# A change to a kernel

A Trainium2 kernel in raw Bass. Each change is traced through the code before it is run; then its result is given, and at the end why.

## The kernel

This version passes the check below. Parts that the changes do not touch are left out, as marked.

~~~python
import concourse.bass as bass
from concourse import mybir
from contextlib import ExitStack
I32 = mybir.dt.int32
F32 = mybir.dt.float32
BF16 = mybir.dt.bfloat16
ALU = mybir.AluOpType
ACT = mybir.ActivationFunctionType
AX = mybir.AxisListType
DVE_ONLY = (mybir.EngineType.DVE,)
POOL_ONLY = (mybir.EngineType.Pool,)
PE_ONLY = (mybir.EngineType.PE,)
P = 128
C = 64
# ... lines 15 to 24 left out
SG = 8
PAIRS = SG // 2
CLAMPED = "clamped to the nodes' blocks where it is made"
class Dims:
    def __init__(self, nodes, edges):
# ... lines 30 to 32 left out
        self.T1 = -(-edges // (P * 2 * SG)) * 2 * SG
        self.last_cols = edges - (P - 1) * self.T1
# ... lines 35 to 40 left out
        self.NG = -(-((chunks + self.blocks * (P - 1)) // P) // BODY) * BODY
        self.NCH = self.NG * P
        assert self.T1 * P - edges <= DUMP
# ... lines 44 to 76 left out
def sort_edges(nc, sem, counts, D, K, dram, A, Al, krow, KB, fills, fills32):
    T1, NB, NT, NGC, E = D.T1, D.NB, D.NT, D.NG, D.E
    NG = T1 // SG
# ... lines 80 to 82 left out
    with ExitStack() as ctx:
# ... lines 84 to 87 left out
        keyi = sb("keyi", [P, 2, T1], I32)
        parti = sb("parti", [P, T1], I32)
        keyf = sb("keyf", [P, 4, T1 + SG], F32)
        hilo = sb("hilo", [P, NG + 1, 2, 2, SG], BF16)
        w1 = sb("w1", [P, SG + T1], F32)
# ... lines 93 to 96 left out
        rowb = sb("rowb", [P, 2, 2, SG, P], F32)
# ... lines 98 to 124 left out
        ea = sb("ea", [P, 2, SG, C], F32)
        ea16 = sb("ea16", [P, 2, SG, 16], F32)
# ... lines 127 to 147 left out
        with nc.Block() as block:
            @block.sync
            def _(sp):
                sp.wait_ge(s_ph, 1)
                for k, name in ((0, "dst"), (1, "src")):
                    n = (P - 1) * T1
                    sp.dma_start(keyi[0:P - 1, k, :], dram[name][0:n].rearrange("(p t) -> p t", t=T1)).then_inc(s_key, 16)
                    sp.dma_start(keyi[P - 1:P, k, 0:D.last_cols], dram[name][n:E].rearrange("(p t) -> p t", p=1)).then_inc(s_key, 16)
                n = (P - 1) * T1
                ew = dram["edge_weight1"].rearrange("e one -> (e one)")
                sp.dma_start(w1[0:P - 1, SG:SG + T1], ew[0:n].rearrange("(p t) -> p t", t=T1)).then_inc(s_par, 16)
                sp.dma_start(w1[P - 1:P, SG:SG + D.last_cols], ew[n:E].rearrange("(p t) -> p t", p=1)).then_inc(s_par, 16)
                sp.wait_ge(s_wz, 1)
                for w, name in ((w1d, "L0_gnn_W_fc1"), (w2d, "L0_gnn_W_fc2"), (w3d, "L0_gnn_W_fc3")):
                    for h in range(2):
                        sp.dma_start(w[h * C:(h + 1) * C, h * C:(h + 1) * C], dram[name]).then_inc(s_par, 16)
                for c, name in ((0, "L0_gnn_b_fc1"), (1, "L0_gnn_b_fc2")):
                    for h in range(2):
                        sp.dma_start(bb[h * C:(h + 1) * C, c:c + 1], dram[name].rearrange("(c o) -> c o", o=1)).then_inc(s_par, 16)
                for j in range(SG):
                    sp.dma_start(b3[0:1, j * C:(j + 1) * C], dram["L0_gnn_b_fc3"].rearrange("(o c) -> o c", o=1)).then_inc(s_par, 16)
                sp.dma_start(a16[:, :], dram["L3_gnn_a"][2 * C:2 * C + 16, :].rearrange("c o -> o c").to_broadcast([P, 16])).then_inc(s_par, 16)
                sp.wait_ge(s_par, 16 * 21)
            @block.gpsimd
            def _(pool):
# ... lines 173 to 189 left out
                for q, at in ((0, D.PHANTOM), (1, (NB - 1) * P + NB - 1)):
                    nc.gpsimd.affine_select(out=notph[:, q, :], in_=K.ones[:, :], compare_op=ALU.not_equal, fill=0.0,
                                            base=-at, pattern=[[1, P]], channel_multiplier=P).then_inc(s_tri, 1)
# ... lines 193 to 195 left out
            def _(dve):
# ... lines 197 to 199 left out
                nc.vector.memset(keyf[:, :, T1:T1 + SG], 0.0)
# ... lines 201 to 208 left out
                for k in range(2):
                    nc.vector.tensor_copy(keyf[:, 1 + k, 0:T1], keyi[:, k, :])
                    step(dve, nc.vector.tensor_single_scalar(parti[:, :], keyi[:, k, :], 7, ALU.arith_shift_right))
                    step(dve, nc.vector.tensor_copy(hilo[:, 0:NG, k, 0, :], grouped(parti[:, :])))
                    if k == 0:
                        step(dve, nc.vector.tensor_single_scalar(keyf[:, 0, 0:T1], keyf[:, 1, 0:T1], 0.0, ALU.mult))
                        step(dve, nc.vector.scalar_tensor_tensor(grouped(keyf[:, 0, 0:T1]), hilo[:, 0:NG, 0, 0, :], float(P),
                                                                 grouped(keyf[:, 0, 0:T1]), ALU.mult, ALU.add))
                    else:
                        step(dve, nc.vector.tensor_tensor(grouped(keyf[:, 0, 0:T1]), grouped(keyf[:, 0, 0:T1]),
# ... lines 219 to 221 left out
                step(dve, nc.vector.tensor_copy(keyf[:, 3, 0:T1], parti[:, :]))
        s_oh, s_h = sem("hist_onehot"), sem("hist_added")
        s_kt, s_kco, s_kst = sem("key_rows_turned"), sem("key_rows_copied"), [sem(f"key_rows_stored{u}") for u in range(2)]
        kchunks = [(c, min(P, T1 - c)) for c in range(0, T1, P)]
        with ExitStack() as pctx:
# ... lines 227 to 232 left out
            with nc.Block() as block:
                @block.sync
                def _(sp):
                    for k in range(2):
                        for q, (c, w) in enumerate(kchunks):
                            n = k * len(kchunks) + q
                            sp.wait_ge(s_kco, n + 1)
                            sp.dma_start(krow[k, c:c + w, :], krsb[0:w, n % 2, :]).then_inc(s_kst[n % 2], 16)
# ... lines 241 to 261 left out
                def _(dve):
                    dve.sem_inc(s_h, 2)
# ... lines 264 to 301 left out
                @block.vector
                def _(dve):
                    for k, src, q in ((0, hps[0][:, 0, :], 0), (1, hps[0][:, 1, :], 1), (2, hps[1][:, 0, :], 0)):
                        step(dve, nc.vector.tensor_tensor(hist[:, k, :], src, notph[:, q, :], ALU.mult))
                    step(dve, nc.vector.tensor_single_scalar(nchi[:, :], hist[:, 1, :], float(SLOTS - 1), ALU.add))
                    step(dve, nc.vector.tensor_single_scalar(nchi[:, :], nchi[:, :], 2, ALU.arith_shift_right))
                    step(dve, nc.vector.tensor_copy(nch[:, :], nchi[:, :]))
                    nc.vector.tensor_reduce(rows[:, 0:1], hist[:, 0, :], AX.X, ALU.add).then_inc(s_nc, 1)
                    step(dve, nc.vector.tensor_reduce(rows[:, 1:2], nch[:, :], AX.X, ALU.add))
                    dve.wait_ge(s_nt, 1)
                    step(dve, nc.vector.tensor_copy(nchT[:, :], nps[:, :]))
                    step(dve, nc.vector.tensor_reduce(rows[:, 2:3], nchT[:, :], AX.X, ALU.add))
                    step(dve, nc.vector.tensor_single_scalar(rowi[:, :], rows[:, :], float(P - 1), ALU.add))
                    step(dve, nc.vector.tensor_single_scalar(rowi[:, :], rowi[:, :], 7, ALU.arith_shift_right))
                    nc.vector.tensor_copy(rows[:, :], rowi[:, :]).then_inc(s_d, 1)
                    dve.wait_ge(s_tp, 1)
                    step(dve, nc.vector.tensor_copy(ts[:, :], tps[:, :]))
                    for k, of in ((0, hist[:, 0, :]), (1, nch[:, :]), (2, nchT[:, :])):
                        step(dve, nc.vector.tensor_tensor_scan(base[:, k, :], K.ones[:, :], of, 0.0, ALU.mult, ALU.add))
                        step(dve, nc.vector.tensor_tensor(base[:, k, :], base[:, k, :], of, ALU.subtract))
                        step(dve, nc.vector.tensor_single_scalar(tmp[:, 0:1], ts[:, k:k + 1], float(P), ALU.mult))
                        step(dve, nc.vector.tensor_scalar(base[:, k, :], base[:, k, :], tmp[:, 0:1], None, ALU.add))
                    nc.vector.tensor_copy(tmp[:, 0:1], tmp[:, 0:1]).then_inc(s_nc, 1)
                    dve.wait_ge(s_nt, 2)
                    step(dve, nc.vector.tensor_tensor(dlf[:, :], base[:, 2, :], nps[:, :], ALU.subtract))
                    for part in range(3):
                        step(dve, nc.vector.tensor_copy(K.dl3[:, :, part], dlf[:, :]))
                        if part < 2:
                            step(dve, nc.vector.tensor_tensor(dlf[:, :], dlf[:, :], K.dl3[:, :, part], ALU.subtract))
                    step(dve, nc.vector.tensor_single_scalar(base[:, 1, :], base[:, 1, :], float(SLOTS), ALU.mult))
                    for k, dump in ((0, A_rows), (1, Al_rows)):
                        step(dve, nc.vector.tensor_tensor(base[:, k, :], base[:, k, :], notph[:, k, :], ALU.mult))
                        step(dve, nc.vector.tensor_scalar(tmp[:, :], notph[:, k, :], -float(dump), float(dump), ALU.mult, ALU.add))
                        step(dve, nc.vector.tensor_tensor(base[:, k, :], base[:, k, :], tmp[:, :], ALU.add))
                    for n, (k, c, w) in enumerate(pieces):
                        into = (K.first[:, 0, :], K.cfirst[:, :], bfirst[:, :])[k]
                        row = (K.blk[0:1, 0, :], K.cblk[0:1, 0, :], K.cblk[0:1, 1, :])[k]
                        if c == 0:
                            wait(dve, s_bp, n)
                            nc.vector.tensor_scalar(ge[:, 0:widths[k]], tcol[:, 0:widths[k]], ts[:, k:k + 1], None, ALU.is_ge).then_inc(s_ge, 1)
                        dve.wait_ge(s_bp, n + 1)
                        step(dve, nc.vector.tensor_scalar(into[:, c:c + w], bps[:, 0:w], -1.0, float((NB, D.blocks, D.blocks)[k] - 1), ALU.add, ALU.min))
                        nc.vector.tensor_copy(row[:, c:c + w], into[0:1, c:c + w]).then_inc(s_bc, 1)
                    dve.wait_ge(s_bc, len(pieces))
                    step(dve, nc.vector.tensor_single_scalar(K.first[:, 0, :], K.first[:, 0, :], float(P), ALU.mult))
                    step(dve, nc.vector.tensor_single_scalar(K.cfirst[:, :], K.cfirst[:, :], float(P), ALU.mult))
                    dve.wait_ge(s_dp, 1)
                    step(dve, nc.vector.tensor_copy(K.deg[:, :, :], dps[:, :, 0:NB]))
                @block.tensor
                def _(pe):
                    pe.wait_ge(s_nc, 1)
                    nc.tensor.transpose(nps[:, :], nch[:, :], K.ident[:, :]).then_inc(s_nt, 1)
                    pe.wait_ge(s_d, 1)
                    nc.tensor.matmul(tps[:, :], triU[:, :], rows[:, :], start=True, stop=True).then_inc(s_tp, 1)
                    for k in range(2):
                        m = nc.tensor.transpose(dps[:, k, :], hist[:, 2 * k, :], K.ident[:, :])
                    m.then_inc(s_dp, 1)
                    pe.wait_ge(s_nc, 2)
                    nc.tensor.transpose(nps[:, :], base[:, 1, :], K.ident[:, :]).then_inc(s_nt, 1)
                    for n, (k, c, w) in enumerate(pieces):
                        pe.wait_ge(s_ge, k + 1)
                        wait(pe, s_bc, n)
                        nc.tensor.matmul(bps[:, 0:w], K.ones[:, :], ge[:, c:c + w], start=True, stop=True).then_inc(s_bp, 1)
        look = [ps(f"look{i}", [P, 2, P]) for i in range(4)]
        cps = ps("cps", [P, 2, P])
        otp = ps("otp", [P, SG, P], BF16)
        xps = [ps(f"xps{u}", [P, 512]) for u in range(2)]
        s_ea = [sem(f"edge_attr_loaded{u}") for u in range(2)]
        s_rb = [sem(f"key_rows_loaded{u}") for u in range(2)]
        s_one, s_kc = sem("sort_onehot"), sem("key_columns")
        s_ot, s_oc = sem("onehot_turned"), sem("onehot_copied")
        s_get, s_upd, s_cs = sem("counters_read"), sem("counters_added"), sem("counters_copied")
        s_pick = sem("slots_picked")
        s_pos = sem("slots_ready")
        s_free = sem("record_slots_free")
        s_xt, s_xc, s_m1, s_h1, s_m2, s_h2, s_m3 = (sem("attr_turned"), sem("attr_copied"), sem("fc1_done"), sem("silu1_done"),
                                                    sem("fc2_done"), sem("silu2_done"), sem("fc3_done"))
        s_p16, s_rec = sem("edge_term_products"), sem("records_ready")
        s_sc = [sem(f"scattered{u}") for u in range(2)]
        NK = len(parts)
# ... lines 382 to 424 stand in the diff
                    onehot[:, u, k, h, half:half + SG // 2, :], bcast(K.iotab[:, :], 1, [P, SG // 2, P]),
                    bcast(hilo[:, bass.ds(g, 1), k, h, half:half + SG // 2].rearrange("p o t -> p (o t)"), 2, [P, SG // 2, P]),
                    ALU.is_equal).then_inc(s_one, 1)
            @block.vector
            def _(dve):
                def weights(g, u):
                    v = 1 - u
                    dve.wait_ge(s_m3, g + 1)
                    nc.vector.tensor_tensor(rec[:, v, :, 0:C], xps[v][:, :].rearrange("p (t c) -> p t c", c=C),
                                            bcast(w1[:, bass.ds(g * SG, SG)], 2, [P, SG, C]), ALU.mult).then_inc(s_rec, 1)
                dve.sem_inc(s_rec, 2)
                dve.sem_inc(s_free, 2)
                for part in range(NK):
                    onehots(0, 0, part)
# ... lines 439 to 445 stand in the diff
                        for j in range(SG):
                            dve.wait_ge(s_pick, g * SG + j + 1)
                            odd = j % 2
                            for k in range(2):
                                nc.vector.scalar_tensor_tensor(junk[:, j % 4, k, 1 - odd:2, :], rowb[:, u, k, j - odd:j + 1, :],
                                                               keycol[:, u, 1 - k, j:j + 1], earlier[:, 1 - odd:2, :],
                                                               ALU.is_equal, ALU.mult, accum_out=cnt[:, u, k, j:j + 1])
                            dve.wait_ge(s_get, g * SG + j + 1)
                            for k in range(2):
                                m = nc.vector.scalar_tensor_tensor(junk[:, j % 4, k, 2, :], look[j % 4][:, k, :], 1.0,
                                                                   onehot[:, u, k, 1 - k, j, :], ALU.mult, ALU.mult,
                                                                   accum_out=sel[:, u, k, j:j + 1])
                            m.then_inc(s_pick, 1)
                            if j < NK:
                                onehots(g + 1, 1 - u, j)
                            if j == 2:
                                weights(g, u)
                            if j == 6:
                                dve.wait_ge(s_free, g + 1)
                                dve.wait_ge(s_p16, g + 1)
                                nc.vector.tensor_reduce(rec[:, u, :, EC], prod16[:, :, :], AX.X, ALU.add)
                                nc.vector.tensor_copy(rec[:, u, :, DST:DST + 3], keycol[:, u, 1:4, :].rearrange("p k t -> p t k"))
                        dve.wait_ge(s_pick, (g + 1) * SG + 4)
                        nc.vector.tensor_tensor(pos[:, u, :, :], cnt[:, u, :, :], sel[:, u, :, :], ALU.add).then_inc(s_pos, 1)
                weights(NG, NG % 2)
            @block.gpsimd
            def _(pool):
                with pool.Fori(0, NG // 2) as i:
                    for u in range(2):
                        g = i * 2 + u
                        pool.wait_ge(s_pos, g + 1)
                        pool.wait_ge(s_rec, g + 4)
                        pool.nop(nofuse=True)
                        for j in range(SG):
                            for k, out, row in ((0, A, rec[:, u, j, :]), (1, Al, rec[:, u, j, DST:DST + 4])):
                                nc.gpsimd.indirect_dma_start(
                                    out=out, out_offset=bass.IndirectOffsetOnAxis(ap=pos[:, u, k, j:j + 1], axis=0),
                                    in_=row, in_offset=None).then_inc(s_sc[u], 16)
                for u in range(2):
                    pool.wait_ge(s_sc[u], NG // 2 * 2 * SG * 16)
            @block.scalar
            def _(act):
                def counters(c, n):
                    act.wait_ge(s_upd, n + 1)
                    nc.scalar.copy(Csb[:, c % 4, :, :], cps[:, :, :]).then_inc(s_cs, 1)
                def keycols(g, u):
                    nc.scalar.copy(keycol[:, u, :, :], keyf[:, :, bass.ds(g * SG, SG)]).then_inc(s_kc, 1)
                def turn_copy(g, u):
                    act.wait_ge(s_ot, g + 1)
                    nc.scalar.copy(ohT[:, u, :, :], otp[:, :, :]).then_inc(s_oc, 1)
                counters(0, 0)
                turn_copy(0, 0)
                keycols(0, 0)
                counters(1, 1)
                act.wait_ge(s_kc, 1)
                nc.scalar.activation(warm[:, :], keycol[:, 0, 0, 0:1], ACT.Silu)
                with act.Fori(0, NG // 2) as i:
                    for u in range(2):
                        g = i * 2 + u
                        v = 1 - u
                        for j in range(SG):
                            if j % 2 == 0:
                                counters(j // 2 + 2, g * PAIRS + j // 2 + 2)
                            if j == 1:
                                act.wait_ge(s_xt, g + 1)
                                nc.scalar.copy(eaT[:, :], xps[u][:, :]).then_inc(s_xc, 1)
                            if j == 4:
                                turn_copy(g + 1, v)
                            if j == 3:
                                act.wait_ge(s_m1, g + 1)
                                nc.scalar.activation(h1[:, :], xps[u][:, :], ACT.Silu, bias=bb[:, 0:1]).then_inc(s_h1, 1)
                            if j == 5:
                                act.wait_ge(s_m2, g + 1)
                                nc.scalar.activation(h2[:, :], xps[u][:, :], ACT.Silu, bias=bb[:, 1:2]).then_inc(s_h2, 1)
                            if j == 3:
                                act.wait_ge(s_pick, g * SG + 4)
                                keycols(g + 1, v)
            @block.tensor
            def _(pe):
                def turn(g, u):
                    wait(pe, s_oc, g)
                    for j in range(SG):
                        m = nc.tensor.transpose(otp[:, j, :], onehot[:, u, 0, 0, j, :], K.identb[:, :])
                    m.then_inc(s_ot, 1)
                def added(c, tiles):
                    nc.tensor.matmul(cps[:, :, :], K.ident[:, :], Csb[:, (c - 1) % 4, :, :], start=True, stop=False)
                    for n, (u, j) in enumerate(tiles):
                        m = nc.tensor.matmul(cps[:, :, :], onehot[:, u, 0, 0, j, :], lo_and_cell(onehot, u, j),
                                             start=False, stop=n == len(tiles) - 1)
                    m.then_inc(s_upd, 1)
                nc.tensor.matmul(xps[1][:, :], K.zero[:, :], bcast(K.zero[:, :], 1, [P, 4, P]), start=True, stop=True).then_inc(s_m3, 1)
                pe.sem_inc(s_pick, 4)
                nc.tensor.matmul(cps[:, :, :], K.ident[:, :], base[:, 0:2, :], start=True, stop=True).then_inc(s_upd, 1)
                pe.wait_ge(s_one, 2)
                turn(0, 0)
                pe.wait_ge(s_one, HALF0)
                pe.wait_ge(s_cs, 1)
                added(1, [(0, 0), (0, 1)])
                with pe.Fori(0, NG // 2) as i:
                    for u in range(2):
                        g = i * 2 + u
                        v = 1 - u
                        pe.wait_ge(s_oc, g + 1)
                        pe.wait_ge(s_one, (g + 1) * NK)
                        for j in range(SG):
                            if j == SG - 2:
                                pe.wait_ge(s_one, (g + 1) * NK + HALF0)
                            if j % 2 == 0:
                                pe.wait_ge(s_cs, g * PAIRS + j // 2 + 2)
                                ahead = (u, j + 2) if j + 2 < SG else (v, 0)
                                added(j // 2 + 2, [ahead, (ahead[0], ahead[1] + 1)])
# ... lines 557 to 563 stand in the diff
                                                            ea[:, u, 2 * q:2 * q + 2, :].rearrange("p t c -> p (t c)"), K.ident[:, :])
                                m.then_inc(s_xt, 1)
                            if j == 3:
                                pe.wait_ge(s_one, (g + 1) * NK + 2)
                                turn(g + 1, v)
                            if j == 3:
                                pe.wait_ge(s_xc, g + 1)
                                nc.tensor.matmul(xps[u][:, :], w1d[:, :], eaT[:, :], start=True, stop=True).then_inc(s_m1, 1)
                            if j == 5:
                                pe.wait_ge(s_h1, g + 1)
                                nc.tensor.matmul(xps[u][:, :], w2d[:, :], h1[:, :], start=True, stop=True).then_inc(s_m2, 1)
                            if j == 7:
                                pe.wait_ge(s_h2, g + 1)
                                nc.tensor.matmul(xps[u][:, :], K.ones[0:1, :], b3[0:1, :], start=True, stop=False)
                                for q in range(SG // 2):
                                    m = nc.tensor.matmul(xps[u][:, q * P:(q + 1) * P], h2[:, q * P:(q + 1) * P], w3d[:, :],
                                                         start=False, stop=q == SG // 2 - 1)
                                m.then_inc(s_m3, 1)
        counts.release((s_oc, NG + 1), (s_ot, NG + 1), (s_one, (NG + 1) * NK), (s_kc, NG + 1), (s_get, NG * SG), (s_upd, NG * PAIRS + 2),
                       (s_cs, NG * PAIRS + 2), (s_pick, NG * SG + 4), (s_rec, NG + 3), (s_free, NG),
                       (s_m3, NG + 1), *[(s, NG) for s in (s_pos, s_xt, s_xc, s_m1, s_h1, s_m2, s_h2, s_p16)],
                       *[(s, NG // 2 * 64) for s in s_ea], *[(s, NG // 2 * 32) for s in s_rb])
def largest_piece(width, most):
    return max(w for w in range(16, most + 1, 16) if width % w == 0)
def lo_and_cell(onehot, u, j):
    return onehot[:, u, :, :, j, :].rearrange("p k h e -> p (k h) e")[:, 1:3, :]
class Shared:
    pass
def skewed(eng, n, stages, enter=None):
    first = max(a for a, _ in stages)
    lastly = -min(min(a for a, _ in stages), 0)
    def step(i, u, low, high):
        for ahead, run in stages:
            q = u + ahead
            if low is not None and q < low or high is not None and q >= high:
                continue
            run(i + q // RING, q % RING)
    for s in range(-first, 0):
        step(0, s, 0, n * RING)
    def body(i, last):
        if enter is not None:
            enter(i)
        for u in range(RING):
            step(i, u, 0 if isinstance(i, int) and i == 0 else None, RING if last else None)
    loop(eng, n, body)
    for s in range(RING, RING + lastly):
        step(n - 1, s, None, RING)
class Count:
    def __init__(self, s):
        self.sem = s
        self.base = 0
class Counts:
    def __init__(self, sem):
        self.make, self.known, self.free = sem, {}, []
    def get(self, name, fresh=False):
        if name not in self.known:
            self.known[name] = self.free.pop() if self.free and not fresh else Count(self.make(name))
        return self.known[name]
    def end(self, prefix):
        for name in [x for x in self.known if x.startswith(prefix)]:
            self.free.append(self.known.pop(name))
    def release(self, *ended):
        for s, n in ended:
            c = Count(s)
            c.base = n
            self.free.append(c)
def finished(*added):
    for s, n in added:
        s.base += n
def wait(eng, s, value):
    if isinstance(value, int) and value <= 0:
        return
    if isinstance(s, Count):
        eng.wait_ge(s.sem, value + s.base)
    else:
        eng.wait_ge(s, value)
def loop(eng, n, body):
    body(0, n == 1)
    if n > 2:
        with eng.Fori(1, n - 1) as i:
            body(i, False)
    if n > 1:
        body(n - 1, True)
def node_stage(nc, counts, D, K, name, kin, weights, widths, feed, evict, table=None, bias=True):
    n = D.NB // 8
    tw = table.shape[1] if table is not None else 4
    rows = kin + 1 if bias else kin
    with ExitStack() as ctx:
        fed = ctx.enter_context(nc.sbuf_tensor(f"{name}_fed", [P, 2, 4, kin], F32))
        fedT = ctx.enter_context(nc.sbuf_tensor(f"{name}_fedT", [P, 2, 4 * P], F32))
        stage = ctx.enter_context(nc.sbuf_tensor(f"{name}_stage", [P, 2, 4, tw], F32))
        turned = [ctx.enter_context(nc.psum_tensor(f"{name}_turned{u}", [P, 4 * P], F32)) for u in range(2)]
        prod = [[ctx.enter_context(nc.psum_tensor(f"{name}_prod{u}{c}", [P, 4, w], F32)) for c, w in enumerate(widths)]
                for u in range(2)]
        s_fed, s_turn, s_copy, s_mm, s_ev = (counts.get("node_fed"), counts.get("node_turned"), counts.get("node_copied"),
                                             counts.get("node_products"), counts.get("node_evicted"))
        s_one = counts.get("node_ones")
        s_tab = [counts.get(f"node_stored{u}") for u in range(2)]
        with nc.Block() as block:
            @block.gpsimd
            def _(pool):
                nc.gpsimd.memset(stage[:, :, :, :], 0.0).then_inc(s_one.sem, 1)
            @block.vector
            def _(dve):
                def fed_group(i, u):
# ... lines 669 to 676 left out
                def body(i, last):
                    for u in range(2):
                        g = i * 2 + u
                        wait(dve, s_mm, g + 1)
                        if table is not None:
# ... lines 682 to 717 left out
            if table is not None:
                @block.sync
                def _(sp):
                    view = table.rearrange("(g j p) c -> p g j c", j=4, p=P)
                    def body(i, last):
                        for u in range(2):
                            g = i * 2 + u
                            wait(sp, s_ev, g + 1)
                            sp.dma_start(view[:, bass.ds(g, 1), :, :].rearrange("p o j c -> p (o j) c"), stage[:, u, :, :]).then_inc(s_tab[u].sem, 16)
# ... lines 727 to 729 left out
        finished(*[(s, 2 * n) for s in (s_fed, s_turn, s_copy, s_mm, s_ev)], (s_one, 2 if bias else 1),
                 *[(s, 16 * n) for s in s_tab if table is not None])
def layer_norm(nc, counts, D, K, name, out=None):
    NB = D.NB
    with ExitStack() as ctx:
# ... lines 735 to 740 left out
        with nc.Block() as block:
# ... lines 742 to 759 left out
            if out is not None:
                @block.sync
                def _(sp):
                    full = D.N // P
                    wait(sp, s_x, 1)
                    sp.dma_start(out[0:full * P, :].rearrange("(b p) c -> p b c", p=P), K.x[:, 0:full, :]).then_inc(s_out.sem, 16)
                    if D.N > full * P:
                        sp.dma_start(out[full * P:D.N, :], K.x[0:D.N - full * P, full, :]).then_inc(s_out.sem, 16)
                    wait(sp, s_out, 32 if D.N > full * P else 16)
# ... lines 769 to 776 left out
def load_nodes(nc, sem, D, K, dram):
    s_z, s_x = sem("nodes_zeroed"), sem("nodes_loaded")
    with nc.Block() as block:
# ... lines 780 to 783 left out
        def _(sp):
            full = D.N // P
            sp.wait_ge(s_z, 1)
            sp.dma_start(K.x[:, 0:full, :], dram["x"][0:full * P, :].rearrange("(b p) c -> p b c", p=P)).then_inc(s_x, 16)
            if D.N > full * P:
                sp.dma_start(K.x[0:D.N - full * P, full, :], dram["x"][full * P:D.N, :]).then_inc(s_x, 16)
            sp.wait_ge(s_x, 32 if D.N > full * P else 16)
def score_edges(nc, sem, counts, D, K, A, tabS, tabD, wkv, al, V):
    NT = D.NT
# ... lines 793 to 946 left out
def segment_softmax(nc, counts, D, K, name, X, heads, k, slope=None, last=None):
    NT, NSLOT = D.NT, D.NSLOT
    chunks = D.chunks()
    with ExitStack() as ctx:
# ... lines 951 to 1031 left out
        turns = stores = loads = 0
# ... lines 1033 to 1040 left out
        with nc.Block() as block:
# ... lines 1042 to 1046 left out
            def _(dve):
# ... lines 1048 to 1050 left out
                if last is not None:
# ... lines 1052 to 1056 left out
        for h in range(heads):
# ... lines 1058 to 1060 left out
            with nc.Block() as block:
                @block.sync
                def _(sp):
# ... lines 1064 to 1066 left out
                    if last is not None:
                        wait(sp, s_v, h + 1)
                        sp.dma_start(md.rearrange("(p t) -> p t", p=P), run[:, 1, :]).then_inc(s_w.sem, 16)
                    wait(sp, s_w, 32 + 16 * (h + 1) * (2 if last is not None else 1))
                @block.vector
                def _(dve):
                    wait(dve, s_ld, 16 * (4 + h))
                    if slope is not None:
# ... lines 1075 to 1093 left out
                    if last is not None:
# ... lines 1095 to 1110 left out
            receive(sd, lambda c, w: X[:, c:c + w, h], turns, loads)
            turns += nch
            loads += nch
            if last is not None:
                receive(md, lambda c, w: last[:, c:c + w], turns, loads)
                turns += nch
                loads += nch
        finished(*[(s, (stores + 1 - u) // 2 * 16) for u, s in enumerate(s_a)],
                 *[(s, (loads + 1 - u) // 2 * 16) for u, s in enumerate(s_b)],
                 (s_t, turns), (s_c, turns), (s_st, steps[0]), *[(s, heads) for s in (s_e, s_r, s_cr, s_cp, s_x)],
                 (s_v, heads if last is not None else 0), (s_ld, 16 * (3 + heads)),
                 (s_w, 32 + 16 * heads * (2 if last is not None else 1)), (s_i, 1 + heads))
def weighted_sum(nc, counts, D, K, name, k, V, X, heads, acc, last=None, spare=None):
    n = D.NT // BODY
    width = C + heads + (1 if last is not None else 0)
    half = RING // 2
    with ExitStack() as ctx:
        rows = ctx.enter_context(nc.sbuf_tensor(f"{name}_rows", [P, RING, G, C], F32))
        msg = ctx.enter_context(nc.sbuf_tensor(f"{name}_msg", [P, RING, G, REC], F32))
        if spare is None or spare.shape[1] < RING * G * P:
# ... lines 1131 to 1133 left out
        other = ctx.enter_context(nc.sbuf_tensor(f"{name}_other", [P, D.NB, width], F32))
        sums = ctx.enter_context(nc.sbuf_tensor(f"{name}_sums", [P, half, G, width], F32))
# ... lines 1136 to 1141 left out
        def add(on, eng, y, i, u, blocks):
            if u // half != y:
                return
            for j in range(G):
# ... lines 1146 to 1153 left out
                new = part[u][:, j:j + 1, 0:width] if y == 0 else sums[:, u - half, j:j + 1, :]
                on.tensor_tensor(to[:, bass.ds(b, 1), 0:width], to[:, bass.ds(b, 1), 0:width], new, ALU.add).then_inc(s_acc[y].sem, 1)
# ... lines 1156 to 1158 left out
        with nc.Block() as block:
# ... lines 1160 to 1186 left out
            def _(pe):
                def body(i, last_):
                    for u in range(RING):
# ... lines 1190 to 1197 left out
                        for j in range(G):
                            m = nc.tensor.matmul(part[u][:, j, 0:width], oh[:, u, j, :], msg[:, u, j, 0:width], start=True, stop=True)
# ... lines 1200 to 1202 left out
            def _(dve):
# ... lines 1204 to 1215 left out
                nc.vector.tensor_tensor(acc[:, :, 0:width], acc[:, :, 0:width], other[:, :, :], ALU.add)
            @block.scalar
            def _(act):
                def extras(i, u):
# ... lines 1220 to 1222 left out
                    if last is not None:
                        m = nc.scalar.copy(msg[:, u, :, C + heads], last[:, bass.ds(g * G, G)])
                    m.then_inc(s_ex.sem, 1)
                def copy_sums(i, u):
                    if u >= half:
                        wait(act, s_mm, i * RING + u + 1)
                        wait(act, s_acc[1], ((i - 1) * half + u - half + 1) * G)
                        nc.scalar.copy(sums[:, u - half, :, :], part[u][:, :, 0:width]).then_inc(s_sum.sem, 1)
# ... lines 1231 to 1240 left out
def read_cells(nc, sem, D, K, Al, KB, krA, krB, kbD):
    NG, NCH = D.NG, D.NCH
# ... lines 1243 to 1246 left out
    with ExitStack() as ctx:
# ... lines 1248 to 1261 left out
        s_idx, s_sc, s_kl = sem("rc_indices"), sem("rc_keys_scattered"), sem("rc_keys_loaded")
# ... lines 1263 to 1308 left out
        with nc.Block() as block:
            @block.sync
            def _(sp):
                at = kbD[0:1, 0:1]
                def body(i, last):
                    for u in range(2):
                        wait(sp, s_mm, (i * 2 + u) * BODY - 2 * BODY + BODY)
                        sp.dma_start(kbb[:, u, :, :].rearrange("p g e -> p (g e)"),
                                     bass.AP(tensor=at.tensor, offset=at.offset + (i * 2 + u) * (BODY * P), ap=[[0, P], [1, BODY * P]])).then_inc(s_kb[u], 16)
# ... lines 1318 to 1345 left out
        with nc.Block() as block:
# ... lines 1347 to 1356 left out
            def _(pool):
                pool.wait_ge(s_idx, 3)
                pool.nop(nofuse=True)
                for g in range(NG):
                    nc.gpsimd.indirect_dma_start(out=KB, out_offset=bass.IndirectOffsetOnAxis(ap=K.cidx[:, g:g + 1], axis=0),
                                                 in_=slo[:, g, :], in_offset=None).then_inc(s_sc, 16)
                pool.wait_ge(s_sc, 16 * NG)
# ... lines 1364 to 1370 left out
def row_of(kr, g):
    at = kr[0:1, 0:1]
    return bass.AP(tensor=at.tensor, offset=at.offset + g * (SLOTS * P), ap=[[0, P], [1, SLOTS * P]])
def expand_rows(nc, counts, D, K, name, t3, toA, toB):
    W = 3 * C
    n = D.NG // RING
    lists = [q for q in ((0, K.krA, toA), (1, K.krB, toB)) if q[2] is not None]
    with ExitStack() as ctx:
# ... lines 1379 to 1390 left out
        with nc.Block() as block:
            @block.sync
            def _(sp):
# ... lines 1394 to 1398 left out
                def store(i, u):
                    g = i * RING + u
                    if toB is not None:
# ... lines 1402 to 1409 left out
            def _(pool):
                if toA is not None:
# ... lines 1412 to 1418 left out
            def _(dve):
# ... lines 1420 to 1425 left out
                def evict(i, u):
                    g = i * RING + u
                    if toA is not None:
# ... lines 1429 to 1434 left out
            def _(act):
                def evict(i, u):
                    g = i * RING + u
                    if toB is not None:
# ... lines 1439 to 1462 left out
def sum_rows(nc, counts, D, K, name, acc, fromB, fromA):
    W = 3 * C
    n = D.NG // RING
    lists = [q for q in ((0, K.keyA, fromB), (1, K.keyB, fromA)) if q[2] is not None]
    with ExitStack() as ctx:
# ... lines 1468 to 1477 left out
        with nc.Block() as block:
            @block.sync
            def _(sp):
                if fromA is not None:
# ... lines 1482 to 1488 left out
            def _(pool):
                if fromB is not None:
# ... lines 1491 to 1533 left out
def attention_rows(nc, counts, D, K, name, t3, YB, XB, dn):
    W = C + 2
    n = D.NG // RING
    with ExitStack() as ctx:
# ... lines 1538 to 1549 left out
        view = XB[0:D.NCH, :].rearrange("(g p) c -> p g c", p=P)
        with nc.Block() as block:
            @block.sync
            def _(sp):
# ... lines 1554 to 1558 left out
                def store(i, u):
                    g = i * RING + u
                    wait(sp, s_ev[1], g + 1)
                    sp.dma_start(view[:, bass.ds(g, 1), :].rearrange("p o c -> p (o c)"),
# ... lines 1563 to 1632 left out
def attention_maxima(nc, counts, D, K, name, XB, YB, score, top):
# ... lines 1634 to 1636 left out
    with ExitStack() as ctx:
# ... lines 1638 to 1657 left out
        view = YB[0:D.NCH, :].rearrange("(g p) c -> p g c", p=P)
        with nc.Block() as block:
            @block.sync
            def _(sp):
                def load(i, u):
# ... lines 1663 to 1665 left out
                    sp.dma_start(rows[1][:, w, :, :, :].rearrange("p v r c -> p v (r c)"), view[:, bass.ds(q * QUAD, QUAD), :]).then_inc(s_in[1][w].sem, 16)
                    for k, kr in enumerate((K.krA, K.krB)):
                        at = kr[0:1, 0:1]
                        wait(sp, s_pen, 2 * (q - 1))
                        sp.dma_start(keys[k][:, w, :, :].rearrange("p v e -> p (v e)"),
                                     bass.AP(tensor=at.tensor, offset=at.offset + q * (QUAD * SLOTS * P), ap=[[0, P], [1, QUAD * SLOTS * P]])).then_inc(s_key[k][w].sem, 16)
# ... lines 1672 to 1785 left out
def attention_sums(nc, counts, D, K, name, XB, YB, score, M3, accT):
# ... lines 1787 to 1789 left out
    E = 2 * QUAD
    with ExitStack() as ctx:
# ... lines 1792 to 1808 left out
        view = YB[0:D.NCH, :].rearrange("(g p) c -> p g c", p=P)
        with nc.Block() as block:
            @block.sync
            def _(sp):
                def load(i, u):
                    q = i * RING + u
                    for k, kr in enumerate((K.krA, K.krB)):
                        at = kr[0:1, 0:1]
                        wait(sp, s_ohT[k], q)
                        sp.dma_start(keys[k][:, :, :].rearrange("p v e -> p (v e)"),
                                     bass.AP(tensor=at.tensor, offset=at.offset + q * (QUAD * SLOTS * P), ap=[[0, P], [1, QUAD * SLOTS * P]])).then_inc(s_key[k].sem, 16)
                def load_rows(i, u):
                    q = i * RING + u
                    wait(sp, s_msg, (q - 1) * E)
                    sp.dma_start(rows[1][:, u % 2, :, :, :].rearrange("p v r c -> p v (r c)"), view[:, bass.ds(q * QUAD, QUAD), :]).then_inc(s_in[1][u % 2].sem, 16)
# ... lines 1824 to 1953 left out
def load_params(nc, sem, K, dram, sb):
# ... lines 1955 to 1961 left out
    with ExitStack() as ctx:
# ... lines 1963 to 1966 left out
        with nc.Block() as block:
            @block.sync
            def _(sp):
# ... lines 1970 to 1974 left out
                for c, nm in ((0, "L0_gnn_W_src"), (1, "L0_gnn_W_dst"), (2, "L0_gnn_Wq")):
                    load(K.w_tab[0:C, c * C:(c + 1) * C], dram[nm])
                load(K.w_tab[C:C + 1, 0:C], dram["L0_gnn_b_src"].rearrange("(o c) -> o c", o=1))
                load(K.w_tab[C:C + 1, 2 * C:3 * C], dram["L0_gnn_bq"].rearrange("(o c) -> o c", o=1))
                load(K.w_kv[0:C, :], dram["L0_gnn_W_kv"])
                load(K.w_kv[C:C + 1, :], dram["L0_gnn_b_kv"].rearrange("(o c) -> o c", o=1))
                load(K.w_proj[0:C, :], dram["L0_gnn_W_proj"])
                load(K.w_proj[C:C + 1, :], dram["L0_gnn_b_proj"].rearrange("(o c) -> o c", o=1))
                load(raw[:, :], dram["L1_gnn_W"])
                load(K.w_l1[C:C + 1, :], dram["L1_gnn_b"].rearrange("(o c) -> o c", o=1))
                load(K.w_l2[0:C, :], dram["L2_gnn_weight1"])
                load(K.w_l2[C:2 * C, :], dram["L2_gnn_weight2"])
                load(K.w_l3[:, 0:C], dram["L3_gnn_W"])
                for s in range(2):
                    load(arow[:, s, :], dram["L3_gnn_a"][s * C:(s + 1) * C, :].rearrange("c o -> o c").to_broadcast([C, C]))
# ... lines 1990 to 2020 left out
def build(nc, dram, out):
    D = Dims(dram["x"].shape[0], dram["src"].shape[0])
    K = Shared()
    NB, NT, NSLOT = D.NB, D.NT, D.NSLOT
    with ExitStack() as ctx:
# ... lines 2026 to 2029 left out
        def node_dram(name, width):
            return nc.dram_tensor(name, (NB * P, width), F32).ap()
        counts = Counts(sem)
        NG, NCH = D.NG, D.NCH
# ... lines 2034 to 2038 left out
        def rows_dram(name, n, width, d):
            return nc.dram_tensor(name, (n, width), d).ap()
# ... lines 2041 to 2046 left out
        krow = nc.dram_tensor("sort_key_rows", (2, D.T1, P), F32).ap()
        RW, AW = 3 * C * SLOTS, (C + 2) * SLOTS
        XB = rows_dram("rows_by_src", NCH, RW, BF16)
        YB = rows_dram("dst_rows_by_src", 2 * NCH, RW, BF16)
# ... lines 2051 to 2058 left out
        sort_edges(nc, sem, counts, D, K, dram, A, Al, krow, KB, fills, fills32)
# ... lines 2060 to 2067 left out
        load_params(nc, sem, K, dram, sb)
        load_nodes(nc, sem, D, K, dram)
# ... lines 2070 to 2244 left out
def own_attention(nc, sem, counts, D, K, tab, sd, node, accT):
    NB = D.NB
# ... lines 2247 to 2266 left out
def kernel(**inputs):
# ... lines 2268 to 2272 left out
    arrays, dram = {}, {}
    for name, value in inputs.items():
        a = _np.ascontiguousarray(value)
        arrays[f"in_{name}_dram"] = a
        dram[name] = nc.dram_tensor(f"in_{name}_dram", a.shape, _mybir.dt.from_np(a.dtype), kind="ExternalInput").ap()
    out = nc.dram_tensor("out_x", inputs["x"].shape, F32, kind="ExternalOutput").ap()
    build(nc, dram, out)
    r = _run(nc, [arrays], core_ids=[0])
    return r.results[0]["out_x"]
~~~

## The check

Each version is built for the chip and then run in the instruction-level simulator with its race detector on. The run must end, and the outputs must be finite and agree with the reference within bounds. A version can fail by a data race, a semaphore race, a deadlock, NaN or inf, wrong values, a read of memory that it has not written, or a refusal by the build. The simulator fills memory that was never written with NaN and refuses most reads of bytes that still belong to an earlier tile.

## Change 1, to the kernel above

~~~diff
--- before.py
+++ after.py
@@ -382,43 +382,43 @@
         with nc.Block() as block:
             @block.sync
             def _(sp):
-                def loads(i, rows_hi, after=None):
+                def loads(i, full, after=None):
                     for u in range(2):
                         g = i * 2 + u
                         if after is not None:
                             sp.wait_ge(s_pick, (after * 2 + u + 1) * SG + 4)
-                        for k in range(2):
-                            at = krow[k, 0:1, 0:1]
-                            sp.dma_start(rowb[:, u, k, :, :].rearrange("p t e -> p (t e)"),
-                                         bass.AP(tensor=at.tensor, offset=at.offset + g * (SG * P), ap=[[0, P], [1, SG * P]])).then_inc(s_rb[u], 16)
+                        at = krow[0, 0:1, 0:1]
+                        sp.dma_start(rowb[:, u, :, :, :].rearrange("p k t e -> p k (t e)"),
+                                     bass.AP(tensor=at.tensor, offset=at.offset + g * (SG * P),
+                                             ap=[[0, P], [T1 * P, 2], [1, SG * P]])).then_inc(s_rb[u], 16)
                         if after is not None:
                             sp.wait_ge(s_xt, after * 2 + u + 1)
                             sp.wait_ge(s_p16, after * 2 + u + 1)
-                        for lo, hi in ((0, 112), (112, rows_hi)):
-                            for buf, view in ((ea, ea_v), (ea16, ea16_v)):
-                                sp.dma_start(buf[lo:hi, u, :, :], view(lo, hi, g)).then_inc(s_ea[u], 16)
-                        if after is not None:
-                            sp.wait_ge(s_sc[u], (after + 1) * 2 * SG * 16)
-                            sp.sem_inc(s_free, 1)
-                def view_of(name, width):
-                    full = dram[name][0:(P - 1) * T1, :].rearrange("(p t) c -> p t c", t=T1)
-                    tail = dram[name][112 * T1:112 * T1 + (P - 113) * T1, :].rearrange("(p t) c -> p t c", t=T1)
-                    def view(lo, hi, g):
-                        if hi <= P - 1:
-                            return full[lo:hi, bass.ds(g * SG, SG), :]
-                        return bass.AP(tensor=tail.tensor, offset=tail.offset + g * (SG * width),
-                                       ap=[[T1 * width, hi - lo], [width, SG], [1, width]])
-                    return view
-                ea_v, ea16_v = view_of("edge_attr_64", C), view_of("edge_attr_16", 16)
+                        for buf, name, width in ((ea, "edge_attr_64", C), (ea16, "edge_attr_16", 16)):
+                            if full:
+                                sp.dma_start(buf[:, u, :, :], rows_of(name, width, 0, P, g)).then_inc(s_ea[u], 16)
+                            else:
+                                for lo, hi in ((0, 112), (112, P - 1)):
+                                    sp.dma_start(buf[lo:hi, u, :, :], rows_of(name, width, lo, hi, g)).then_inc(s_ea[u], 16)
+                def freed(i):
+                    for u in range(2):
+                        sp.wait_ge(s_sc[u], (i + 1) * 2 * SG * 16)
+                        sp.sem_inc(s_free, 1)
+                def rows_of(name, width, lo, hi, g):
+                    at = dram[name][lo * T1:lo * T1 + 1, 0:1]
+                    return bass.AP(tensor=at.tensor, offset=at.offset + g * (SG * width),
+                                   ap=[[T1 * width, hi - lo], [width, SG], [1, width]])
                 full_bodies = D.last_cols // (2 * SG)
                 sp.wait_ge(s_fill, 16 * (3 + len(fills) + len(fills32)))
-                loads(0, P)
+                loads(0, True)
                 if full_bodies > 1:
                     with sp.Fori(0, full_bodies - 1) as i:
-                        loads(i + 1, P, i)
+                        loads(i + 1, True, i)
+                        freed(i)
                 if full_bodies < NG // 2:
                     with sp.Fori(full_bodies - 1, NG // 2 - 1) as i:
-                        loads(i + 1, P - 1, i)
+                        loads(i + 1, False, i)
+                        freed(i)
             def onehots(g, u, part):
                 k, h, half = parts[part][0], parts[part][1], parts[part][2] * (SG // 2)
                 nc.vector.tensor_tensor(
@@ -439,7 +439,7 @@
                 with dve.Fori(0, NG // 2) as i:
                     for u in range(2):
                         g = i * 2 + u
-                        dve.wait_ge(s_ea[u], (i + 1) * 64)
+                        dve.wait_ge(s_ea[u], (i + 1) * 32)
                         nc.vector.tensor_tensor(prod16[:, :, :], ea16[:, u, :, :], bcast(a16[:, :], 1, [P, SG, 16]), ALU.mult).then_inc(s_p16, 1)
                         dve.wait_ge(s_rb[u], (i + 1) * 32)
                         dve.wait_ge(s_kc, g + 1)
@@ -557,7 +557,7 @@
                             pe.wait_ge(s_pick, g * SG + j + 1)
                             nc.tensor.matmul(look[j % 4][:, :, :], ohT[:, u, j, :], Csb[:, j // 2 % 4, :, :], start=True, stop=True).then_inc(s_get, 1)
                             if j == 1:
-                                pe.wait_ge(s_ea[u], (i + 1) * 64)
+                                pe.wait_ge(s_ea[u], (i + 1) * 32)
                                 pe.wait_ge(s_rec, g + 2)
                                 for q in range(SG // 2):
                                     m = nc.tensor.transpose(xps[u][:, q * P:(q + 1) * P],
~~~

### Trace

1. The diff, hunk by hunk.
   - `loads(i, full, after)` replaces `rows_hi` by a flag.
   - The two `krow` loads per group, one per `k`, become one load into `rowb[:, u, :, :, :]`, with `.then_inc(s_rb[u], 16)`.
   - The four edge-attribute loads (two partition ranges, two buffers) become two in the full case. They remain four, over 0..112 and 112..127, in the other. All increment `s_ea[u]` by 16.
   - `view_of` gives way to `rows_of`, a hand-built pattern on the DRAM side.
   - The wait on `s_sc[u]` with `sp.sem_inc(s_free, 1)` moves out of `loads` into `freed(i)`, after both values of `u`.
   - The VectorE wait on `s_ea[u]` goes from `(i + 1) * 64` to `(i + 1) * 32`. The TensorE wait changes likewise.
   - The VectorE wait on `s_rb[u]` stands as context: `dve.wait_ge(s_rb[u], (i + 1) * 32)`.

2. The merged `krow` load: is its pattern right? `krow` has shape (2, T1, P), so plane 1 starts T1*P elements after plane 0, and `[T1 * P, 2]` steps exactly that. The inner run `[1, SG * P]` is 1024 elements at offset g*1024. The leading `[0, P]` broadcasts to 128 partitions. The destination is `[P, 2, 1024]` with partitions in dim 0 only, and `rowb` is `[P, 2, 2, SG, P]`, so `(t e)` merges contiguously. A repeated source is legal, as the Trainium skill says in its DMA rules. The bytes written are those that the two old loads wrote.

3. The count of `s_rb`. Lines 382 to 424 stand whole in the diff, and `s_rb` is made just above them by `sem(f"key_rows_loaded{u}")`. Its only increment in this block is the one `.then_inc(s_rb[u], 16)` in `loads`. Formerly `for k in range(2)` issued it twice per group, giving 32 per trip of `i`. Now it is issued once, giving 16 per trip.
   - After `loads(0, True)`: `s_rb[0]` = 16 and `s_rb[1]` = 16.
   - VectorE at i = 0, u = 0 needs `s_rb[0] >= 32`.
   - Question: can another increment arrive while VectorE stands there? The next comes from `loads(1, ...)`, which is followed in step 4.

4. The sync engine's next actions. After `loads(0, True)` it enters a `Fori` and runs `loads(i + 1, True, i)` with i = 0, or the `False` form if there are few full bodies. For u = 0 its first instruction is `sp.wait_ge(s_pick, (after * 2 + u + 1) * SG + 4)` = 1*8 + 4 = 12. `s_pick` starts with `pe.sem_inc(s_pick, 4)`, and grows by 1 in each `m.then_inc(s_pick, 1)` of the VectorE `j` loop. That loop comes after the `s_rb` wait in the same trip. So `s_pick` stays at 4, sync waits for 12, and VectorE waits for 32 on a semaphore at 16. Neither can move.

5. Does VectorE truly reach that wait? Its prologue runs `onehots(0, 0, part)` and two `sem_inc`s. In the loop `dve.wait_ge(s_ea[u], 32)` is met, because the full case issues two loads of 16 on `s_ea[0]`. The `prod16` product then runs, and the next line is the `s_rb` wait. If anything earlier held it, the kernel would still not proceed. If NG // 2 were 1, no second load would exist at all and 32 would still never come. The Trainium skill says that a DMA's completion raises its semaphore by the increment asked for, here 16, however many engines carry it. Merging two loads therefore does not preserve 32.

6. `freed` after both loads: could it hang by itself? VectorE at j = 6 of group g waits `s_free >= g + 1`, and `dve.sem_inc(s_free, 2)` covers g = 0 and 1. `loads(1, ..., 0)` for u = 1 needs `s_pick` = 20, that is all of group 1, which needs `s_free` = 2 only. `freed(0)` then raises it to 4 for groups 2 and 3. A middle trip i gives 2*(i+1)+2 before groups 2i+2 and 2i+3 need at most 2i+4. This order closes on those numbers.

7. The `s_ea` counts. The full trips give 32 each, matching `(i + 1) * 32` in both consumers. In a partial trip the four loads give 64, while the consumers ask for 32 more. The wait could then be met by two of four loads, with the others still writing `ea` or `ea16`. That matters only if the second loop runs, when `full_bodies < NG // 2`. The closing `counts.release` also still names `NG // 2 * 64` for `s_ea`. These are real mismatches, but later than the first trip.

8. `rows_of`: for the full case lo = 0, hi = P, steps `[T1 * width, 128]`, `[width, SG]`, `[1, width]`. Partition 127 reads rows from 127*T1 + g*SG on, which lie inside the edge list while `full_bodies` bounds g by `last_cols`. In the partial case hi = 127 leaves partition 127 of `ea` alone, as `P - 1` did before. Destinations are whole partition ranges starting at 0 or 112. Nothing here is refused by a rule seen.

9. Weighing. The `s_rb` wait is a certain stop on every schedule, at the first trip of the sort loop, before any partial body is reached. The `s_ea` fault would need a run that gets past it. PE, ScalarE and Pool then also stall, on `s_pick` or `s_pos`. The forecast is a deadlock.

Verdict before the run: it deadlocks (chance of passing: 2 in 100).

### Result

The version deadlocked.

~~~text
DeadlockException: Deadlock detected!
simulate(): machine quiescent with 6 timeline(s) still parked — deadlock:
  Core 0: PE waits for DVE, DVE waits for PE.
  The program has branches, so an instruction said to be still to come may never run.
  Core 0: PE is stuck at I-1420 (EventSemaphore, just before kernel.py:528): sort_onehot (Sem128) is 6 and must be >= 8. DVE I-874 (TensorTensor, kernel.py:424) would add 1, but comes 7 instructions after I-36929, where DVE is stuck; 15 more instructions would add to it.
  Core 0: DVE is stuck at I-36929 (FusedRegOps, just before kernel.py:450): key_rows_loaded0 (Sem126) is 16 and must be >= 32. PE I-4888 (Matmult, kernel.py:706) would add 1, but comes 375 instructions after I-1420, where PE is stuck; 31 more instructions would add to it.
  Core 0: PL is stuck at I-1131 (RegisterAlu, just before kernel.py:481): slots_ready (Sem136) is 0 and must be >= 1. DVE I-987 (TensorTensor, kernel.py:469) would add 1, but comes 59 instructions after I-36929, where DVE is stuck; 16 more instructions would add to it.
  Core 0: ACT is stuck at I-1274 (Activation, kernel.py:516): fc1_done (Sem140) is 0 and must be >= 1. PL I-8015 (TensorTensor, kernel.py:1155) would add 1, but comes 1384 instructions after I-1131, where PL is stuck; 52 more instructions would add to it.
  Core 0: SP is stuck at I-36907 (FusedRegOps, just before kernel.py:391): slots_picked (Sem135) is 4 and must be >= 12. DVE I-873 (TensorScalarPtr, kernel.py:455) would add 1, but comes 5 instructions after I-36929, where DVE is stuck; 19 more instructions would add to it.
~~~

## Trying a fix

Steps 3 to 5 found it: `key_rows_loaded0` is `s_rb[0]`, at 16 where DVE demands 32, while SP waits for `s_pick` 12 at 4. Step 7's `s_ea` mismatch needs mending too: partial trips must add 32, and `counts.release` must record both new totals.

~~~diff
--- before.py
+++ after.py
@@ -399,6 +399,5 @@
                                 sp.dma_start(buf[:, u, :, :], rows_of(name, width, 0, P, g)).then_inc(s_ea[u], 16)
                             else:
-                                for lo, hi in ((0, 112), (112, P - 1)):
-                                    sp.dma_start(buf[lo:hi, u, :, :], rows_of(name, width, lo, hi, g)).then_inc(s_ea[u], 16)
+                                sp.dma_start(buf[0:P - 1, u, :, :], rows_of(name, width, 0, P - 1, g)).then_inc(s_ea[u], 16)
                 def freed(i):
                     for u in range(2):
@@ -442,5 +441,5 @@
                         dve.wait_ge(s_ea[u], (i + 1) * 32)
                         nc.vector.tensor_tensor(prod16[:, :, :], ea16[:, u, :, :], bcast(a16[:, :], 1, [P, SG, 16]), ALU.mult).then_inc(s_p16, 1)
-                        dve.wait_ge(s_rb[u], (i + 1) * 32)
+                        dve.wait_ge(s_rb[u], (i + 1) * 16)
                         dve.wait_ge(s_kc, g + 1)
                         for j in range(SG):
@@ -583,5 +582,5 @@
                        (s_cs, NG * PAIRS + 2), (s_pick, NG * SG + 4), (s_rec, NG + 3), (s_free, NG),
                        (s_m3, NG + 1), *[(s, NG) for s in (s_pos, s_xt, s_xc, s_m1, s_h1, s_m2, s_h2, s_p16)],
-                       *[(s, NG // 2 * 64) for s in s_ea], *[(s, NG // 2 * 32) for s in s_rb])
+                       *[(s, NG // 2 * 32) for s in s_ea], *[(s, NG // 2 * 16) for s in s_rb])
 def largest_piece(width, most):
     return max(w for w in range(16, most + 1, 16) if width % w == 0)
~~~

Each trip now adds 16 to `s_rb[u]` and 32 to `s_ea[u]`, in full and partial bodies alike, matching every printed wait and the released bases. The next loads come behind `s_pick`, `s_xt` and `s_p16`, so no early increment can fill a wait. The partial load covers 127 partitions in one piece, which puts it on one engine but moves the same bytes. The main risk is a hidden fault from `freed` or the later reuse of these semaphores; both counts close on paper. Chance of passing: 88 in 100.

The patched version passed the check.

The pass confirms that the deadlock is gone and that `freed` and the merged pattern hold; the patched version was not run on a chip. The patch cures the fault without adding order. No run tested the `s_ea` and release hunks alone. It gives up the split of partial loads at partition 112. For the deadlock, `.then_inc(s_rb[u], 32)` on the merged load should serve too, with its wait and release entry left alone; that form was not run.

## Why change 1 failed

A wait for at least a count passes only if the increments that can run before it add up to that count. The rule comes from the code's arithmetic and the message. Before the change, the two `krow` loads per group supplied the whole count of each trip, with none left to come from behind the wait. A chip would hang too: no instruction able to run raises the semaphore, and the skill pages name unsatisfiable waits as a cause of hangs.

The trace in hindsight. The forecast of a deadlock was right. Steps 3 and 4 decided it. One detail of step 9 is false: it has PE, ScalarE and Pool stall on `s_pick` or `s_pos`. The message has PE on `sort_onehot` (`s_one`) and ACT on `fc1_done` (`s_m1`); only Pool is on `slots_ready` (`s_pos`). The forecast does not rest on it.

Step 7's recount of `s_ea` holds, but the fault it names was never seen in a run: the deadlock came first, and the patched version mends it. Whether the partial loop ran stays open, since `last_cols` depends on sizes not printed. The patched version keeps the placement of `freed` and the merged pattern, so its pass bears out steps 6 and 2 as far as the simulator goes.

To carry over. When several DMAs that increment one semaphore are merged into one, recount the total per trip against every wait on it and against any final value recorded for its reuse.
